# A change to a kernel

A Trainium2 kernel in raw Bass. Each change is traced through the code before it is run; then its result is given, and at the end why.

## The inputs

The reference program's inputs, by name, type and shape:

~~~text
x: float32 [64, 64, 256]
ctx_2048: float32 [64, 64, 256]
mask_BxS2_ff1: float32 [64, 64]
g_xattn: float32 [2]
g_ffn: float32 [2]
L0_xattn_Wq: float32 [64, 64]
L0_xattn_bq: float32 [64]
L0_xattn_Wk: float32 [64, 64]
L0_xattn_bk: float32 [64]
L0_xattn_Wv: float32 [64, 64]
L0_xattn_bv: float32 [64]
L0_xattn_Wo: float32 [64, 64]
L0_xattn_bo: float32 [64]
L0_ffn_router_w: float32 [256, 8]
L0_ffn_gate_proj: float32 [8, 256, 128]
L0_ffn_up_proj: float32 [8, 256, 128]
L0_ffn_down_proj: float32 [8, 128, 256]
L1_xattn_Wq: float32 [256, 256]
L1_xattn_bq: float32 [256]
L1_xattn_Wk: float32 [256, 256]
L1_xattn_bk: float32 [256]
L1_xattn_Wv: float32 [256, 256]
L1_xattn_bv: float32 [256]
L1_xattn_Wqf: float32 [64, 16]
L1_xattn_Wkf: float32 [64, 16]
L1_xattn_Wo: float32 [256, 256]
L1_xattn_bo: float32 [256]
L1_ffn_ln_w: float32 [256]
L1_ffn_ff_ln_w: float32 [256]
L1_ffn_wq: float32 [256, 2048]
L1_ffn_wk: float32 [256, 512]
L1_ffn_wv: float32 [256, 512]
L1_ffn_wo: float32 [2048, 256]
L1_ffn_wg: float32 [256, 16]
L1_ffn_w1: float32 [16, 256, 256]
L1_ffn_w3: float32 [16, 256, 256]
L1_ffn_w2: float32 [16, 256, 256]
~~~

## The kernel

This version passes the check below. Parts that the changes do not touch are left out, as marked.

~~~python
from contextlib import ExitStack
import numpy as np
import concourse.bass as bass
from concourse import mybir
fp32 = mybir.dt.float32
fp32r = mybir.dt.float32r
ALU = mybir.AluOpType
ACT = mybir.ActivationFunctionType
AX = mybir.AxisListType.X
BATCH, SEQ, DIM = 64, 64, 256
ROWS = BATCH * SEQ
PART = 128
# ... lines 13 to 23 left out
def past(eng, sem, count):
    if not (isinstance(count, int) and count <= 0):
        eng.wait_ge(sem, count)
# ... lines 27 to 42 left out
class Router:
# ... lines 44 to 126 left out
    def scale(self, act, g, row):
# ... lines 128 to 131 left out
        for i in range(self.GRP):
# ... lines 133 to 136 left out
            else:
                act.activation(self.rows[:, t, :], row(t), ACT.Copy, scale=self.rstd[:, i:i + 1]).then_inc(self.row_ready, 1)
# ... lines 139 to 145 left out
    def keep_turned(self, act, n, src, ht):
        act.wait_ge(self.t_ready, n + 1)
        past(act, self.s_ready, n // self.pieces)
        act.activation(ht, src, ACT.Copy).then_inc(self.ht_ready, 1)
# ... lines 150 to 159 left out
    def keep_scores(self, act, g, tiles, src):
# ... lines 161 to 163 left out
        act.activation(self.score[:, g * tiles:(g + 1) * tiles, 0:self.EXPERTS],
                       src.rearrange("p (t e) -> p t e", t=tiles), ACT.Copy).then_inc(self.score_out, 1)
# ... lines 166 to 189 left out
        mm = pe.matmul(ranks, self.tri[:], self.picked[:], start=True, stop=False)
# ... lines 191 to 194 left out
    def keep_ranks(self, act, src):
        act.wait_ge(self.rank_ready, 1)
        act.activation(self.kept[:], src[:, 0:self.EXPERTS * (self.n + 1)], ACT.Copy).then_inc(self.rank_out, 1)
# ... lines 198 to 237 left out
    def keep_map(self, act, src):
        act.wait_ge(self.map_ready, 1)
        act.activation(self.map_row[:], src[0:1, 0:self.blocks], ACT.Copy).then_inc(self.map_out, 1)
# ... lines 241 to 257 left out
            dve.tensor_tensor(same, self.key[:], self.top8[:, :, k:k + 1].to_broadcast([PART, n, E]), ALU.is_equal
                              ).then_inc(route, ticks.one())
            dve.wait_ge(route, ticks.n)
            dve.tensor_tensor(same, same, weight[:], ALU.mult).then_inc(route, ticks.one())
            dve.wait_ge(route, ticks.n)
            dve.tensor_reduce(self.wk[:, :, k], same, AX, ALU.add).then_inc(self.wk_ready, 1)
            dve.wait_ge(self.wk_ready, k + 1)
        dve.wait_ge(self.map_out, 1)
        dve.tensor_scalar_min(self.expert, self.map_row[:], float(E - 1)).then_inc(self.expert_ready, 1)
    def send(self, pool, first, last):
        to = self.c["moe_rows"][self.h]
        if first == 0:
            pool.wait_ge(self.idx_ready, 1)
        for n in range(first, min(last, self.n * self.TOP)):
            t, k = divmod(n, self.TOP)
            pool.indirect_dma_start(
                out=to, out_offset=bass.IndirectOffsetOnAxis(ap=self.slot[:, t, k:k + 1], axis=0),
                in_=self.rows[:, t, :], in_offset=None, bounds_check=self.blocks * PART - 1, oob_is_err=False
            ).then_inc(self.sent, 16)
    def tables(self, nc):
        made = lambda n, s, d: nc.dram_tensor(f"{self.stage}_{n}", s, d, kind="Internal").ap()
        self.out = self.c[self.stage + "_tables"] = (made("slots", (PART, self.n, self.TOP), U32),
                                                     made("weights", (PART, self.n, self.TOP), fp32),
                                                     made("block_experts", (1, self.blocks), U32))
    def leave(self, sp):
        sp.wait_ge(self.idx_ready, 1)
        sp.dma_start(self.out[0], self.slot).then_inc(self.saved, 16)
        sp.wait_ge(self.wk_ready, self.TOP)
        sp.dma_start(self.out[1], self.wk).then_inc(self.saved, 16)
        sp.wait_ge(self.expert_ready, 1)
        sp.dma_start(self.out[2], self.expert).then_inc(self.saved, 16)
    def finish(self, sp):
        sp.wait_ge(self.saved, 48)
        sp.wait_ge(self.sent, 16 * self.n * self.TOP)
CLEAR = 768
CLEARS, MORE = (16, 11), 5
def stage_softmax_attention(nc, x_in, x_out, ctx, c):
    HEADS, GROUPS, KC, T, HALF, PAIRS = 16, 4, 8, 256, 2, 8
    SPLIT = 3 * KC
    LOAD, RING, KEEP = 4, 16, 4
    ROUTED, STRETCH, SENDS = MOE_TILES["moe0"][0], 4, 4
    st = ExitStack()
    sb = lambda n, s, d=fp32: st.enter_context(nc.sbuf_tensor("soft_" + n, s, d))
    sem = lambda n: nc.alloc_semaphore("soft_" + n)
    with st:
        w_in = sb("w_in", [PART, 5, PART])
        w_out = sb("w_out", [PART, PART])
        cos_t, sin_t = sb("cos", [PART, 2 * T]), sb("sin", [PART, 2 * T])
        cols = sb("cols", [PART, 8])
        ident_f, ident = sb("ident_f", [PART, PART]), sb("ident", [PART, PART], fp32r)
        gate, shift = sb("gate", [PART, 1]), sb("shift", [PART, 1])
        half_neg = sb("half_neg", [PART, 1])
        blank = sb("blank", [PART, CLEAR // PART * DIM])
        xt, ct = sb("xt", [PART, RING, T]), sb("ct", [PART, RING, T])
        stats, mv = sb("stats", [PART, 6]), sb("mv", [PART, 2])
        var_eps, rstd, low = sb("var_eps", [PART, 1]), sb("rstd", [PART, 1]), sb("low", [PART, 1])
        xn = sb("xn", [PART, 2, T])
        by_cos, by_sin = sb("by_cos", [PART, 2 * T]), sb("by_sin", [PART, 2 * T])
        roped = sb("roped", [PART, 2 * T])
        parts = sb("parts", [PART, 2, 4, T], fp32r)
        rep = sb("rep", [PART, 4, GROUPS, 2 * T], fp32r)
        top = sb("top", [PART, 2, HALF, PART], fp32r)
        peak = sb("peak", [PART, 2, T], fp32r)
        vaug = sb("vaug", [PART, 4, HALF, HEADS, 32])
        prob = sb("prob", [PART, 4, 2, 2 * T])
        o_raw = sb("o_raw", [PART, 2, GROUPS, T])
        packed, sums = sb("packed", [PART, 2, T]), sb("sums", [PART, 2, T])
        rsum, on = sb("rsum", [PART, T]), sb("on", [PART, 2, T])
        y, xo = sb("y", [PART, 2, T]), sb("xo", [PART, KEEP, T])
# ... lines 327 to 334 stand in the diff
        last = moe_blocks(MOE_TILES["moe1"][1], 16, 4) * PART
        c["moe_ys"] = nc.dram_tensor("moe_ys", (last, DIM), fp32, kind="Internal").ap()
        blanks += [c["moe_ys"][last - (n + 1) * CLEAR:last - n * CLEAR, :] for n in range(MORE)]
        const_in, zeroed, gate_ready, shift_ready = sem("const_in"), sem("zeroed"), sem("gate"), sem("shift")
        ident_ready, rep_init, bias_mm = sem("ident"), sem("rep_init"), sem("bias_mm")
        x_in_s, c_in_s = ([sem(f"{n}{i}") for i in range(RING // LOAD)] for n in ("x", "c"))
        stats_ready, var_ready, rstd_ready, xn_ready = sem("stats"), sem("var"), sem("rstd"), sem("xn")
        low_ready = sem("low")
        qk_ready, qkrot_ready, v_ready = sem("qk"), sem("qkrot"), sem("v")
        cos_done, sin_done, roped_ready = sem("cosd"), sem("sind"), sem("roped")
        hi_ready, lo_ready, vaug_ready = sem("hi"), sem("lo"), sem("vaug")
        rep_in, peak_in = [sem(f"rep{i}") for i in range(4)], [sem(f"peak{i}") for i in range(2)]
        a_ready, a_done, peak_ready = sem("a"), sem("a_done"), sem("peak_out")
        b_ready, prob_ready, pv_done, o_out = sem("b"), sem("prob"), sem("pv"), sem("o_out")
        pack_in = [sem(f"pack{i}") for i in range(2)]
        rsum_ready, on_ready, wo_ready = sem("rsum"), sem("on"), sem("wo")
        y_ready, xo_ready = sem("y"), sem("xo")
        stored = [sem(f"stored{i}") for i in range(KEEP)]
        cleared = [sem(f"cleared{i}") for i in range(2)]
        route.tables(nc)
        NCONST = 6
        REP, PACK = 16 * 12, 16 * 8
        live = lambda n: 0 <= n < TILES
        routed = lambda n: 0 <= n < ROUTED
        RANK = ROUTED + 6
        every = range(-5, TILES + 3)
        def pair(k):
            return k // 2, (2 * (k % 2), 2 * (k % 2) + 1)
        with nc.Block() as block:
            @block.sync
            def _(sp):
                for dst, src in ((w_in, c["sa_w_in"]), (w_out, c["sa_w_out"]), (cos_t, c["sa_cos"]),
                                 (sin_t, c["sa_sin"]), (cols, c["sa_cols"]), (ident_f, c["ident"])):
                    sp.dma_start(dst[:], src).then_inc(const_in, 16)
                def load(m):
                    past(sp, xo_ready, LOAD * (m - 3))
                    past(sp, v_ready, LOAD * (m - 3))
                    at = slice(LOAD * (m % 4), LOAD * (m % 4) + LOAD)
                    for buf, src, done in ((xt, x_in, x_in_s), (ct, ctx, c_in_s)):
                        sp.dma_start(buf[:, at, :], src[LOAD * m:LOAD * (m + 1)].rearrange("t p d -> p t d")
                                     ).then_inc(done[m % 4], 16)
                load(0)
                load(1)
                route.load(sp)
                sp.wait_ge(zeroed, 6)
                for i in every:
                    if 0 <= i < len(blanks):
                        sp.dma_start(blanks[i].rearrange("(p r) d -> p (r d)", p=PART), blank[:]).then_inc(cleared[int(i >= CLEARS[0])], 16)
                    n = i + 3
                    if live(n):
                        sp.wait_ge(lo_ready, n + 1)
                        sp.wait_ge(hi_ready, n + 1)
                        sp.wait_ge(rep_init, 1)
                        past(sp, b_ready, 2 * PAIRS * (n - 3))
                        for j in range(4):
                            of = slice(32 * j, 32 * j + 32)
                            for row, which in ((0, slice(1, 4, 2)), (KC, slice(1, 3)), (2 * KC, slice(0, 4, 3))):
                                to = slice(32 * j + row, 32 * j + row + KC)
                                sp.dma_start(rep[to, n % 4, :, :].bitcast(fp32), parts[of, n % 2, which, :].bitcast(fp32)).then_inc(rep_in[n % 4], 16)
                    if live(i - 3):
                        sp.wait_ge(xo_ready, i - 2)
                        sp.dma_start(x_out[i - 3], xo[:, (i - 3) % KEEP, :]).then_inc(stored[(i - 3) % KEEP], 16)
                    if (i + 9) % LOAD == 0 and 2 <= (i + 9) // LOAD < TILES // LOAD:
                        load((i + 9) // LOAD)
                    n = i + 1
                    if live(n):
                        sp.wait_ge(peak_ready, n + 1)
                        for j in range(4):
                            at = 32 * j + SPLIT
                            sp.dma_start(rep[at:at + 1, n % 4, :, 0:T].bitcast(fp32), peak[4 * j:4 * j + 4, n % 2, :].bitcast(fp32)
# ... lines 405 to 412 left out
            def _(pool):
                pool.memset(half_neg[:], -0.5).then_inc(zeroed, 1)
                pool.memset(roped[:], 0.0).then_inc(zeroed, 1)
                pool.memset(blank[:], 0.0).then_inc(zeroed, 1)
                pool.memset(top[:].bitcast(fp32), 0.0).then_inc(zeroed, 1)
                pool.memset(vaug[:], 0.0).then_inc(zeroed, 1)
                pool.wait_ge(zeroed, 5)
                pool.memset(vaug[:, :, :, :, KC:2 * KC], 1.0).then_inc(zeroed, 1)
                pool.wait_ge(zeroed, 6)
                route.clear(pool)
                pool.wait_ge(rep_init, 1)
                for i in every:
                    t = i - 3
                    if live(t):
                        pool.wait_ge(y_ready, t + 1)
                        past(pool, stored[t % KEEP], 16 * (t // KEEP))
                        past(pool, route.row_ready, min(t - KEEP + 1, ROUTED))
                        pool.tensor_tensor(xo[:, t % KEEP, :], y[:, t % 2, :], xt[:, t % RING, :], ALU.add
                                           ).then_inc(xo_ready, 1)
                    n = i + 5
                    if live(n):
                        pool.wait_ge(var_ready, n + 1)
                        past(pool, xn_ready, n)
                        pool.tensor_tensor(rstd[:], var_eps[:], half_neg[:], ALU.pow).then_inc(rstd_ready, 1)
                    if routed(i - 4):
                        route.root(pool, i - 4)
                    t = i - 1
                    if live(t):
                        pool.wait_ge(o_out, GROUPS * (t + 1))
                        past(pool, on_ready, t - 1)
                        for j in range(4):
                            to = slice(32 * j, 32 * j + 32)
                            for row, dst in ((0, packed), (KC, sums)):
                                pool.dma_start(dst[to, t % 2, :], o_raw[32 * j + row:32 * j + row + KC, t % 2, :, :]
                                               ).then_inc(pack_in[t % 2], 16)
                    n = i + 4
                    if live(n):
                        pool.wait_ge(cos_done, 2 * (n + 1))
                        pool.wait_ge(sin_done, 2 * (n + 1))
                        past(pool, hi_ready, n)
                        past(pool, lo_ready, n)
                        pool.tensor_tensor(roped[:], by_cos[:], by_sin[:], ALU.add).then_inc(roped_ready, 1)
                        pool.wait_ge(hi_ready, n + 1)
                        pool.tensor_tensor(parts[:, n % 2, 0:4:2, :], roped[:].rearrange("p (n t) -> p n t", n=2),
                                           parts[:, n % 2, 1:4:2, :].bitcast(fp32), ALU.subtract).then_inc(lo_ready, 1)
                    if live(t):
                        pool.wait_ge(rsum_ready, t + 1)
                        past(pool, wo_ready, t - 1)
                        pool.tensor_tensor(on[:, t % 2, :], packed[:, t % 2, :], rsum[:], ALU.mult).then_inc(on_ready, 1)
                    if RANK + 1 < i < TILES:
                        if i == RANK + 2:
                            pool.wait_ge(cleared[0], 16 * CLEARS[0])
                        route.send(pool, SENDS * (i - RANK - 2), SENDS * (i - RANK - 1))
                route.send(pool, SENDS * (TILES - RANK - 2), 2 * ROUTED)
            @block.scalar
            def _(act):
                act.wait_ge(const_in, 16 * NCONST)
                act.wait_ge(zeroed, 6)
                act.activation(gate[:], cols[:, 6:7], ACT.Tanh).then_inc(gate_ready, 1)
                act.activation(rep[:].rearrange("p s g t -> p (s g) t"),
                               roped[:].unsqueeze(1).to_broadcast([PART, 4 * GROUPS, 2 * T]),
                               ACT.Identity, bias=cols[:, 5:6]).then_inc(rep_init, 1)
                def exp(i, k):
                    for h in range(2 if live(i) else 0):
                        act.wait_ge(b_ready, 2 * (PAIRS * i + k) + h + 1)
                        past(act, pv_done, GROUPS * i + k // 2 - 1)
                        act.activation(prob[:, k % 4, h, :], p_b[:, 2 * T * h:2 * T * (h + 1)], ACT.Exp).then_inc(prob_ready, 1)
                def keep(t, g):
                    if live(t):
# ... lines 482 to 488 stand in the diff
                    exp(i, 1)
                    exp(i, 2)
                    keep(i - 1, 3)
                    exp(i, 3)
                    if routed(i - 6):
                        route.keep_scores(act, i - 6, 1, p_x[0][:, T:T + 8])
                    exp(i, 4)
                    keep(i, 0)
                    exp(i, 5)
                    n = i + 5
                    if live(n):
                        act.wait_ge(low_ready, n + 1)
                        past(act, qkrot_ready, n - 1)
                        act.activation(xn[:, n % 2, :], xt[:, n % RING, :], ACT.Identity, bias=low[:], scale=rstd[:]
                                       ).then_inc(xn_ready, 1)
                    n = i + 1
                    if live(n) or live(i + 3):
                        act.wait_ge(v_ready, i + 4)
                    if live(n):
                        past(act, peak_in[n % 2], 64 * (n // 2))
                        act.activation(peak[0:HEADS, n % 2, :], p_x[0][0:HEADS, T:2 * T], ACT.Copy).then_inc(peak_ready, 1)
                    n = i + 3
                    if live(n):
                        past(act, pv_done, GROUPS * (n - 3))
                        act.activation(vaug[:, n % 4, :, :, 0:KC].rearrange("p c h k -> p (c h) k"),
                                       p_x[0][:, 0:T].rearrange("p (n k) -> p n k", k=KC), ACT.Copy).then_inc(vaug_ready, 1)
                    exp(i, 6)
                    keep(i, 1)
                    exp(i, 7)
                    if routed(i - 4):
                        route.scale(act, i - 4, lambda t: xo[:, t % KEEP, :])
                    if routed(i - 5):
                        route.keep_turned(act, i - 5, p_x[0][:, 0:T], turned[:])
                    if i == RANK:
                        route.keep_ranks(act, p_x[0])
                        route.exps(act, ROUTED // STRETCH)
                    if i == RANK + 1:
                        route.keep_map(act, p_x[0])
                    n = i + 4
                    if live(n):
                        act.wait_ge(roped_ready, n + 1)
                        past(act, rep_in[n % 4 - 2], REP * ((n - 2) // 4 + 1) if n >= 2 else 0)
                        act.activation(parts[:, n % 2, 1:4:2, :], roped[:].rearrange("p (n t) -> p n t", n=2), ACT.Copy
                                       ).then_inc(hi_ready, 1)
                    t = i - 2
                    if live(t):
                        act.wait_ge(wo_ready, t + 1)
                        if t == 0:
                            act.wait_ge(shift_ready, 1)
                        past(act, xo_ready, t - 1)
                        act.activation(y[:, t % 2, :], p_x[1][:, 0:T], ACT.Identity, bias=shift[:], scale=gate[:]
                                       ).then_inc(y_ready, 1)
            @block.vector
            def _(dve):
                dve.wait_ge(const_in, 16 * NCONST)
                dve.wait_ge(zeroed, 6)
                dve.tensor_copy(ident[:], ident_f[:]).then_inc(ident_ready, 1)
                route.prepare(dve)
                dve.wait_ge(gate_ready, 1)
                dve.wait_ge(bias_mm, 1)
                dve.tensor_scalar(shift[:], p_x[0][:, 7:8], cols[:, 4:5], gate[:], ALU.add, ALU.mult
                                  ).then_inc(shift_ready, 1)
                def rope(n, rotated):
                    if not live(n):
                        return
                    table, out, done = (sin_t, by_sin, sin_done) if rotated else (cos_t, by_cos, cos_done)
                    dve.wait_ge(qkrot_ready if rotated else qk_ready, n + 1)
                    past(dve, roped_ready, n)
                    for s in range(2):
                        b = 2 * s + int(rotated)
                        dve.scalar_tensor_tensor(out=out[:, s * T:(s + 1) * T], in0=p_x[1][:, s * T:(s + 1) * T],
                                                 scalar=cols[:, b:b + 1], in1=table[:, s * T:(s + 1) * T],
                                                 op0=ALU.add, op1=ALU.mult).then_inc(done, 1)
                def maxima(i, at):
                    n, k = (i + 1, at + 4) if at < 4 else (i + 2, at - 4)
                    if not live(n):
# ... lines 565 to 575 stand in the diff
                    maxima(i, 0)
                    if live(new):
                        dve.wait_ge(x_in_s[new // LOAD % 4], 16 * (new // RING + 1))
                        dve.bn_stats(stats[:], xt[:, new % RING, :]).then_inc(stats_ready, 1)
                        dve.wait_ge(stats_ready, 2 * new + 1)
                        dve.bn_aggr(mv[:], stats[:]).then_inc(stats_ready, 1)
                        dve.wait_ge(stats_ready, 2 * new + 2)
                        past(dve, rstd_ready, new)
                        dve.tensor_scalar_add(var_eps[:], mv[:, 1:2], EPS).then_inc(var_ready, 1)
                    if routed(i - 4):
                        dve.wait_ge(xo_ready, i - 3)
                        route.spread(dve, i - 4, lambda t: xo[:, t % KEEP, :])
                    maxima(i, 1)
                    rope(i + 4, False)
                    maxima(i, 2)
                    maxima(i, 3)
                    rope(i + 4, True)
                    maxima(i, 4)
                    if live(new):
                        dve.wait_ge(rstd_ready, new + 1)
                        dve.scalar_tensor_tensor(out=low[:], in0=mv[:, 0:1], scalar=-1.0, in1=rstd[:],
                                                 op0=ALU.mult, op1=ALU.mult).then_inc(low_ready, 1)
                    maxima(i, 5)
                    maxima(i, 6)
                    if routed(i - 4):
                        route.centre(dve, i - 4)
                    maxima(i, 7)
                    if routed(i - 6) and (i - 5) % STRETCH == 0:
                        route.choose(dve, i - 5 - STRETCH, STRETCH, i - 5)
                    if i == RANK - 1:
                        route.tally(dve)
                    if i == RANK + 1:
                        route.place(dve)
                    if i == RANK + 3:
                        route.weigh(dve)
                    t = i - 1
                    if live(t):
                        dve.wait_ge(pack_in[t % 2], PACK * (t // 2 + 1))
                        past(dve, on_ready, t)
                        dve.reciprocal(rsum[:], sums[:, t % 2, :]).then_inc(rsum_ready, 1)
            @block.tensor
            def _(pe):
                pe.wait_ge(const_in, 16 * NCONST)
                pe.matmul(p_x[0][:, 0:8], w_out[:], cols[:], start=True, stop=True).then_inc(bias_mm, 1)
                pe.wait_ge(ident_ready, 1)
                pe.wait_ge(shift_ready, 1)
                def both(i, k):
                    n, m = (i + 1, k + 4) if k < 4 else (i + 2, k - 4)
                    if live(i) and k == 0:
                        pe.wait_ge(peak_in[i % 2], 64 * (i // 2 + 1))
                    if live(n) and m == 0:
                        pe.wait_ge(rep_in[n % 4], REP * (n // 4 + 1))
                    for h in range(2):
# ... lines 629 to 635 stand in the diff
                                g, rows = pair(k)
                                of, at = slice(32 * rows[h], 32 * rows[h] + SPLIT + 1), T + c * PART
                                mm = pe.matmul(p_b[:, out], rep[of, i % 4, g, at:at + PART], rep[of, i % 4, g, 0:T],
                                               start=True, stop=True)
                                if c == HALF - 1:
                                    mm.then_inc(b_ready, 1)
# ... lines 642 to 648 stand in the diff
                def values(i, g):
                    if not live(i):
                        return
                    pe.wait_ge(prob_ready, 2 * (PAIRS * i + 2 * g + 2))
                    pe.wait_ge(vaug_ready, i + 1)
# ... lines 654 to 660 stand in the diff
                def project(n, rotated):
                    if not live(n):
                        return
                    r = int(rotated)
                    if rotated:
                        pe.wait_ge(cos_done, 2 * (n + 1))
                    else:
                        pe.wait_ge(xn_ready, n + 1)
                        pe.wait_ge(c_in_s[n // LOAD % 4], 16 * (n // RING + 1))
                        past(pe, sin_done, 2 * n)
                        past(pe, y_ready, n - 6)
                    pe.matmul(p_x[1][:, 0:T], w_in[:, r, :], xn[:, n % 2, :], start=True, stop=True)
                    pe.matmul(p_x[1][:, T:2 * T], w_in[:, 2 + r, :], ct[:, n % RING, :], start=True, stop=True
                              ).then_inc(qkrot_ready if rotated else qk_ready, 1)
                for i in every:
                    both(i, 0)
                    project(i + 4, False)
                    both(i, 1)
                    values(i - 1, 3)
                    if routed(i - 6):
                        route.grade(pe, i - 6, 1, p_x[0][:, T:T + 8], turned)
                    both(i, 2)
                    project(i + 4, True)
                    both(i, 3)
                    values(i, 0)
                    both(i, 4)
                    n, v = i + 1, i + 3
                    past(pe, vaug_ready, min(v, TILES))
                    past(pe, peak_ready, min(n, TILES))
                    past(pe, route.score_out, min(i - 5, ROUTED))
                    past(pe, route.ht_ready, min(i - 5, ROUTED))
                    if i > RANK:
                        pe.wait_ge(route.rank_out, 1)
                    if i > RANK + 1:
                        pe.wait_ge(route.map_out, 1)
                    mm = None
                    if live(n):
                        pe.wait_ge(a_done, 2 * PAIRS * (n + 1))
                        for tc in range(HALF):
                            mm = pe.matmul(p_x[0][:, T + tc * PART:T + (tc + 1) * PART], top[:, n % 2, tc, :], ident[:],
                                           start=True, stop=True)
                    if live(v):
                        for sc in range(HALF):
                            mm = pe.matmul(p_x[0][:, sc * PART:(sc + 1) * PART],
                                           ct[:, v % RING, sc * PART:(sc + 1) * PART], w_in[:, 4, :], start=True, stop=True)
                    if mm is not None:
                        mm.then_inc(v_ready, 1)
                    both(i, 5)
                    values(i, 1)
                    both(i, 6)
                    t = i - 2
                    if live(t):
                        pe.wait_ge(on_ready, t + 1)
                        past(pe, sin_done, 2 * min(i + 5, TILES))
                        past(pe, y_ready, t)
                        pe.matmul(p_x[1][:, 0:T], w_out[:], on[:, t % 2, :], start=True, stop=True).then_inc(wo_ready, 1)
                    both(i, 7)
                    if routed(i - 5) or i in (RANK, RANK + 1):
                        past(pe, vaug_ready, min(i + 4, TILES))
                        past(pe, peak_ready, min(i + 2, TILES))
                    if routed(i - 5):
                        route.turn(pe, i - 5, 1, p_x[0], ident_f[:])
                    if i == RANK:
                        route.rank(pe, p_x[0])
                    if i == RANK + 1:
                        route.map_blocks(pe, p_x[0], ident_f)
                    values(i, 2)
def _rows():
    r = np.arange(128)
    return (4 * (r % 4) + r // 32) * 8 + r // 4 % 8
def _tables():
# ... lines 732 to 737 left out
    of = _rows() % 8
    return {"sa_cos": np.concatenate([cos8[of] * s, cos8[of]], 1).astype(f),
            "sa_sin": np.concatenate([sin8[of] * s, sin8[of]], 1).astype(f)}
# ... lines 741 to 751 left out
    for r, at in enumerate(rows):
# ... lines 753 to 762 left out
CHUNK = 512
CHUNKS = ROWS // CHUNK
def stage_experts(nc, name, x_in, x_out, w_gate, w_up, w_down, c, EXPERTS, HIDDEN, TOP, norm, skip=None):
    KC = DIM // PART
# ... lines 767 to 774 left out
    NEW = COUNT[1]
    GRP = 4
    GROUPS = NEW // GRP
# ... lines 778 to 789 left out
    with st:
        def sb(n, s, d=fp32, of=st):
            return of.enter_context(nc.sbuf_tensor(f"{name}_{n}", s, d))
# ... lines 793 to 797 left out
        at = sb("at", [PART, 2, MC, PART])
        with ExitStack() as early:
            raw = sb("raw", [PART, RAWS, KC, W2], of=early)
        with ExitStack() as early:
            x_new, ht = sb("x_new", [PART, NEW, DIM], of=early), sb("ht", [PART, GRP * DIM], of=early)
# ... lines 803 to 815 left out
        bank = lambda n: st.enter_context(nc.psum_tensor(f"{name}_{n}", [PART, CHUNK], fp32))
        p_t, p_gu, p_at, p_y = ([bank(f"{n}{i}") for i in range(2)] for n in ("pt", "pgu", "pat", "py"))
        const_in, gate_ready, table_in = sem("const_in"), sem("gate"), sem("table")
        x_in_s = [sem(f"x{g}") for g in range(GROUPS)]
# ... lines 820 to 832 left out
        behind = lambda b, first: next((g for g in range(GROUPS) if b == first + 3 * g), None)
        MEASURE, SCALE, TURN, GRADE, CHOOSE = (EXPERTS - 1 + i for i in (0, 1, 2, 4, 5))
        RANK = CHOOSE + 3 * GROUPS
# ... lines 836 to 839 left out
        with nc.Block() as block:
            @block.sync
            def _(sp):
# ... lines 843 to 864 left out
                for b in range(-3, ALL):
# ... lines 866 to 871 left out
                    if b + 3 == EXPERTS:
                        sp.wait_ge(wlo_ready, EXPERTS)
                        for g in range(GROUPS):
# ... lines 875 to 899 left out
            def _(pool):
                route.clear(pool)
                for g in range(GROUPS):
# ... lines 903 to 932 left out
            def _(act):
# ... lines 934 to 941 left out
                def high(e):
                    act.wait_ge(raw_in[e % RAWS], 32 * (e // RAWS + 1))
                    if norm == "layer":
                        act.activation(w_hi[:, e, :, :], raw[:, e % RAWS, :, :], ACT.Copy).then_inc(whi_ready, KC)
                    else:
                        for k in range(KC):
                            act.activation(w_hi[:, e, k, :], raw[:, e % RAWS, k, :], ACT.Copy, scale=route.norm_w[:, k:k + 1]
                                           ).then_inc(whi_ready, 1)
                def routing(b):
# ... lines 951 to 960 left out
                    if b == RANK:
                        route.keep_ranks(act, p_y[b % 2])
                        route.exps(act, GROUPS)
                    if b == MAP:
                        route.keep_map(act, p_y[b % 2])
                for b in range(-2, ALL + 2):
                    if b + 2 < EXPERTS:
                        high(b + 2)
                    if b + 2 < ALL:
                        act.wait_ge(xt_mm, b + 3)
                        past(act, gu_mm, b + 1)
                        act.activation(xt_hi[:, b % 2, :, :], p_t[b % 2][:, 0:DIM].rearrange("p (k t) -> p k t", k=KC),
                                       ACT.Copy).then_inc(xhi_ready, 1)
# ... lines 974 to 978 left out
                    if 0 <= b < ALL:
                        act.wait_ge(at_mm, b + 1)
                        past(act, y_mm, b - 1)
                        act.activation(at[:, b % 2, :, :], p_at[b % 2][:, 0:HIDDEN].rearrange("p (m t) -> p m t", m=MC),
                                       ACT.Copy).then_inc(at_ready, 1)
# ... lines 984 to 991 left out
            def _(dve):
# ... lines 993 to 1003 left out
                def routing(b):
# ... lines 1005 to 1011 left out
                    if g is not None:
                        route.choose(dve, GRP * g, GRP, g + 1)
                        if g == GROUPS - 1:
# ... lines 1015 to 1070 left out
            def _(pe):
                pe.wait_ge(const_in, 32)
                pe.wait_ge(table_in, 48)
                def routing(b):
                    bank = p_y[b % 2]
                    for i in range(2):
                        g = behind(b, TURN + i)
                        if g is not None:
                            past(pe, y_ready, b - 1)
                            route.turn(pe, GRP * g + 2 * i, 2, bank, ident[:])
                    g = behind(b, GRADE)
                    if g is not None:
                        past(pe, y_ready, b - 1)
                        route.grade(pe, g, GRP, bank, ht)
                    if b == RANK:
                        past(pe, y_ready, b - 1)
                        route.rank(pe, bank)
                    if b == MAP:
                        past(pe, y_ready, b - 1)
                        route.map_blocks(pe, bank, ident)
# ... lines 1091 to 1167 left out
def stage_linear_attention(nc, x_in, x_out, ctx, c):
    KC, TPC, HEADS, HC, F = 2, CHUNK // PART, 16, 16, 64
    PAIRS, HALF = HEADS // 2, 4
# ... lines 1171 to 1175 left out
    with st:
# ... lines 1177 to 1190 left out
        qf = sb("qf", [PART, 2, PAIRS, CHUNK])
        kf = sb("kf", [PART, 2, HEADS * F])
        vb = sb("vb", [PART, 2, PAIRS, 2, 2, E])
        kv = sb("kv", [PART, 2, PAIRS, 2, 2, E])
        den, rden = sb("den", [PART, HALF, 2]), sb("rden", [PART, HALF, 2])
        on, o_t = sb("on", [PART, 2, DIM]), sb("o_t", [PART, 2, DIM])
        xr, y, xo = sb("xr", [PART, 2, DIM]), sb("y", [PART, DIM]), sb("xo", [PART, 2, DIM])
        bank = lambda n: st.enter_context(nc.psum_tensor(f"la_{n}", [PART, CHUNK], fp32))
        p_t, p_k, p_v, p_kv, p_q, p_y = (bank(n) for n in ("ptt", "pk", "pv", "pkv", "pq", "py"))
        p_p = [bank(f"pp{i}") for i in range(2)]
# ... lines 1201 to 1228 left out
        TRANSPOSE, QK, QF = (1, TPC, 1), (5, 4, 2), (0, PAIRS, 2)
        with nc.Block() as block:
# ... lines 1231 to 1276 left out
            def _(act):
                act.wait_ge(const_in, 16 * 7)
                act.activation(w_hi[:], raw, ACT.Copy).then_inc(whi_ready, 1)
                act.activation(gate[:], cols[:, 4:5], ACT.Tanh).then_inc(gate_ready, 1)
                def chunk_step(ch):
                    new = ch.plus(1)
                    for t in range(TPC):
                        r = Row(ch, t - 1)
                        for half in range(2):
                            if r.live:
# ... lines 1287 to 1289 left out
                                act.activation(kv[0:F, r.slot, HALF * half:HALF * half + HALF, :, 0, :],
                                               p_kv[0:F, 0:HALF * 2 * E].rearrange("p (a b e) -> p a b e", a=HALF, b=2),
                                               ACT.Copy).then_inc(kv_low, 1)
                            for m in due(t, half, *TRANSPOSE) if live(new) else ():
                                act.wait_ge(t_ready, TPC * new.n + m + 1)
                                act.activation(t_hi[:, new.slot, :, :, m * PART:(m + 1) * PART],
                                               p_t[:].rearrange("p (x k t) -> p x k t", x=2, k=KC), ACT.Copy
# ... lines 1297 to 1301 left out
                            for m in due(t, half, *QF) if live(ch) else ():
                                act.wait_ge(qf_mm, PAIRS * ch.n + m + 1)
                                act.activation(qf[:, ch.slot, m, :], p_p[m % 2][:], ACT.Relu).then_inc(qf_ready, 1)
                        r = Row(ch, t - 3)
                        if r.live:
                            act.wait_ge(ot_mm, r.n + 1)
                            past(act, y_mm, r.n - 1)
                            act.activation(o_t[:, r.slot, :], p_y[:, 0:DIM], ACT.Copy).then_inc(ot_ready, 1)
                program(act, chunk_step)
            @block.vector
            def _(dve):
# ... lines 1313 to 1332 left out
                def chunk_step(ch):
                    new = ch.plus(1)
                    for t in range(TPC):
                        now, r1, r2, r4 = Row(ch, t), Row(ch, t - 1), Row(ch, t - 2), Row(ch, t - 4)
                        for half in range(2):
# ... lines 1338 to 1342 left out
                            if r1.live:
# ... lines 1344 to 1346 left out
                                dve.tensor_copy(kv[F:PART, r1.slot, HALF * half:HALF * half + HALF, :, 1, :],
                                                p_kv[F:PART, 0:HALF * 2 * E].rearrange("p (a b e) -> p a b e", a=HALF, b=2)
                                                ).then_inc(kv_high, 1)
                            if now.live and half == 0:
                                dve.wait_ge(v_mm, now.n + 1)
                                for b in range(2):
                                    p = slice(64 * b, 64 * b + 64)
                                    dve.tensor_tensor(vb[p, now.slot, :, :, b, 0:HC],
                                                      p_v[p, 0:DIM].rearrange("p (a h e) -> p a h e", a=PAIRS, h=2),
                                                      bv[p].rearrange("p (a h e) -> p a h e", a=PAIRS, h=2), ALU.add
# ... lines 1357 to 1381 left out
                            if r2.live:
# ... lines 1383 to 1386 left out
                                sums = p_q[:, 0:HALF * 2 * E].rearrange("p (a h e) -> p a h e", a=HALF, h=2)
# ... lines 1388 to 1391 left out
                                dve.tensor_tensor(on[:, r2.slot, half * PART:(half + 1) * PART].rearrange("p (a h e) -> p a h e", a=HALF, h=2),
                                                  sums[:, :, :, 0:HC], rden[:].unsqueeze(3).to_broadcast([PART, HALF, 2, HC]),
# ... lines 1394 to 1396 left out
            def _(pe):
# ... lines 1398 to 1412 left out
                def chunk_step(ch):
                    new = ch.plus(1)
                    for t in range(TPC):
                        now, r1, r2, r3, r4 = (Row(ch, t - d) for d in range(5))
                        for half in range(2):
# ... lines 1418 to 1425 left out
                            if r1.live:
# ... lines 1427 to 1431 left out
                                for a in range(HALF):
                                    pair = HALF * half + a
# ... lines 1434 to 1457 left out
                            for m in due(t, half, *QF) if live(ch) else ():
                                if m >= 2:
                                    pe.wait_ge(qf_ready, PAIRS * ch.n + m - 1)
                                at = WFQ + (m % HALF) * PART
                                products(p_p[m % 2][:], [(w_hi[:, at:at + PART], w_lo[:, at:at + PART],
                                                          qk_hi[:, ch.slot, m // HALF, :],
                                                          qk_lo[:, ch.slot, m // HALF, :])]).then_inc(qf_mm, 1)
                            for m in due(t, half, *QK) if live(new) else ():
                                if m == 0:
                                    pe.wait_ge(tlo_ready, TPC * (new.n + 1))
                                if m < 2:
                                    past(pe, qf_ready, PAIRS * new.n)
# ... lines 1470 to 1479 left out
                            if r2.live:
                                if half == 0 and r2.t == 0:
                                    pe.wait_ge(qf_ready, PAIRS * (r2.ch.n + 1))
# ... lines 1483 to 1485 left out
                                for a in range(HALF):
                                    pair = HALF * half + a
# ... lines 1488 to 1523 left out
QHEADS, KVHEADS, HD, RQ = 32, 8, 64, 4
def stage_causal_attention(nc, x_in, z_out, c):
    KC, PAIRS, TPC, M5 = 2, 4, CHUNK // PART, RQ + 1
# ... lines 1527 to 1530 left out
    UNITS = CHUNKS * PAIRS
    STEPS = 2 * UNITS
    SPC = 2 * PAIRS
# ... lines 1534 to 1536 left out
    with st:
# ... lines 1538 to 1556 left out
        bank = lambda n, w=1: st.enter_context(nc.psum_tensor(f"ca_{n}", [PART, w * CHUNK], fp32))
        p_s, p_p, p_t = bank("ps", 2), bank("pp"), bank("p_t")
        p_o, p_y = [bank(f"po{i}") for i in range(2)], [bank(f"py{i}") for i in range(2)]
# ... lines 1560 to 1613 left out
        with nc.Block() as block:
# ... lines 1615 to 1695 left out
            def _(act):
                act.wait_ge(const_in, 16 * NCONST)
                for n in range(PIECES):
                    cuts = scaled(n)
                    for i, (lo, hi, k) in enumerate(cuts):
                        op = act.activation(w_hi[:, n * PIECE + lo:n * PIECE + hi], raw[:, n * PIECE + lo:n * PIECE + hi], ACT.Copy,
# ... lines 1702 to 1704 left out
                def fetch(u, m):
# ... lines 1706 to 1709 left out
                    act.activation(q_f[:, p % 2, :], p_p[:], ACT.Copy).then_inc(qf_ready, 1)
                def turned(n, t):
                    if live(n):
                        act.wait_ge(pt_mm, 2 * n + t + 1)
                        past(act, pv_ready, n)
                        act.activation(pt[:, t, :], p_t[:], ACT.Copy).then_inc(pt_ready, 1)
                for n in steps:
# ... lines 1717 to 1729 left out
                    if j < 2 and 0 <= ch < CHUNKS:
                        for t in (2 * j, 2 * j + 1):
# ... lines 1732 to 1735 left out
                            act.activation(v[:, t, :], p_p[:], ACT.Copy).then_inc(v_ready, 1)
                    new = fresh(n, 4)
                    if new is not None:
                        for h, turned_rows in enumerate((p_t, p_p)):
                            act.wait_ge(t_ready, 2 * new + h + 1)
                            act.activation(ht_hi[:, :, 2 * h * PART:(2 * h + 2) * PART],
                                           turned_rows[:].rearrange("p (k t) -> p k t", k=KC), ACT.Copy).then_inc(hthi_ready, 1)
                    if live(n - 1):
                        for rho in range(2):
                            act.wait_ge(pv_ready, n)
                            past(act, y_ready, n - 1)
                            act.activation(ot_hi[:, rho:RQ:2, :].rearrange("p r (t q) -> p r t q", t=2),
                                           p_o[rho][:].rearrange("p (t r q) -> p r t q", t=2, r=2), ACT.Copy
                                           ).then_inc(othi_ready, 1)
                    new = fresh(n, 3)
                    if new is not None:
# ... lines 1752 to 1754 left out
                        for t in range(TPC):
                            act.activation(hn[:, t, :], z[:, new % ZB, t, :], ACT.Copy, scale=rstd[:, t:t + 1]
# ... lines 1757 to 1773 left out
            def _(dve):
# ... lines 1775 to 1829 left out
                for n in steps:
# ... lines 1831 to 1896 left out
                    if live(n - 1):
                        for rho in range(2):
                            dve.wait_ge(othi_ready, 2 * (n - 1) + rho + 1)
                            at = ot_hi[:, rho:RQ:2, :].rearrange("p r (t q) -> p r t q", t=2)
                            dve.tensor_tensor(ot_lo[:, rho:RQ:2, :].rearrange("p r (t q) -> p r t q", t=2),
                                              p_o[rho][:].rearrange("p (t r q) -> p r t q", t=2, r=2), at.bitcast(fp32),
                                              ALU.subtract).then_inc(otlo_ready, 1)
            @block.tensor
            def _(pe):
# ... lines 1906 to 1912 left out
                def project(u, m):
                    p = M5 * u + m
                    ch, kp = u // PAIRS, u % PAIRS
# ... lines 1916 to 1932 left out
                def project_values(ch, t):
                    if t % 2 == 0:
                        pe.wait_ge(qf_ready, M5 * (PAIRS * ch + 2) + (0, 3)[t // 2])
# ... lines 1936 to 1981 left out
                def values(n):
# ... lines 1983 to 1985 left out
                    ch, kp = u // PAIRS, u % PAIRS
# ... lines 1987 to 1991 left out
                    for t in range(2):
                        for b in range(2):
                            for rho in range(2):
                                for s in range(2):
                                    rows, at = slice(HD * rho, HD * rho + HD), (2 * kp + s) * HD
                                    quarter = lambda a: a.rearrange("p (t r b q) -> p t r b q", t=2, r=2, b=2)
                                    mm = pe.matmul(quarter(p_o[rho][HD * s:HD * s + HD, :])[:, t, :, b, :],
# ... lines 1999 to 2002 left out
                def project_out(n, t):
# ... lines 2004 to 2006 left out
                    ch, kp = u // PAIRS, u % PAIRS
# ... lines 2008 to 2012 left out
                    mm = products(p_y[h][:, t * DIM:(t + 1) * DIM],
# ... lines 2014 to 2016 left out
                                  start=(kp == 0 and t == 0), stop=(kp == PAIRS - 1 and t == 1))
                    if t == 1:
                        mm.then_inc(y_ready, 1)
                for n in steps:
# ... lines 2021 to 2040 left out
                    if new is not None:
                        pe.wait_ge(hn_ready, TPC * (new + 1))
                        past(pe, pt_ready, 2 * n)
                        past(pe, qf_ready, M5 * PAIRS * new)
# ... lines 2045 to 2053 left out
                    if r is not None:
                        past(pe, pt_ready, 2 * n)
                        pe.wait_ge(qf_ready, M5 * (PAIRS * (r + 2) + 1))
# ... lines 2057 to 2119 left out
~~~

## The check

Each version is built for the chip and then run in the instruction-level simulator with its race detector on. The run must end, and the outputs must be finite and agree with the reference within bounds. A version can fail by a data race, a semaphore race, a deadlock, NaN or inf, wrong values, a read of memory that it has not written, or a refusal by the build. The simulator fills memory that was never written with NaN and refuses most reads of bytes that still belong to an earlier tile.

## Change 1, to the kernel above

~~~diff
--- before.py
+++ after.py
@@ -327,8 +327,10 @@
         turned = sb("turned", [PART, T])
         route = Router(nc, st, "soft", "moe0", 0, c, 8, 2, "layer", 1)
         ps = lambda n, w: st.enter_context(nc.psum_tensor("soft_" + n, [PART, w], fp32))
-        p_a, p_b = ps("pa", 4 * T), ps("pb", 4 * T)
-        p_o, p_x = ([ps(f"{n}{i}", 2 * T) for i in range(2)] for n in ("po", "px"))
+        p_a, p_b = ps("pa", 6 * T), ps("pb", 4 * T)
+        p_both = ps("po", 2 * T)
+        p_o = [p_both[:, 0:T], p_both[:, T:2 * T]]
+        p_x = [ps(f"px{i}", 2 * T) for i in range(2)]
         moe_rows = c["moe_rows"] = [nc.dram_tensor(f"moe_rows{h}", (n * CLEAR, DIM), fp32, kind="Internal").ap()
                                     for h, n in enumerate(CLEARS)]
         blanks = [rows[n * CLEAR:(n + 1) * CLEAR, :] for rows, count in zip(moe_rows, CLEARS) for n in range(count)]
@@ -482,7 +484,7 @@
                         act.wait_ge(pv_done, GROUPS * t + g + 1)
                         if g == 0:
                             past(act, pack_in[t % 2], PACK * (t // 2))
-                        act.activation(o_raw[:, t % 2, g, :], p_o[g % 2][:, 0:T], ACT.Copy).then_inc(o_out, 1)
+                        act.activation(o_raw[:, t % 2, g, :], p_o[g % 2], ACT.Copy).then_inc(o_out, 1)
                 for i in every:
                     exp(i, 0)
                     keep(i - 1, 2)
@@ -565,11 +567,12 @@
                         return
                     g, rows = pair(k ^ 1)
                     for h, j in enumerate(rows):
+                        bank = (2 * (PAIRS * n + k) + h) % 3
                         dve.wait_ge(a_ready, 2 * (PAIRS * n + k) + h + 1)
                         if k == h == 0:
                             past(dve, peak_ready, n - 1)
                         heads = top[:, n % 2, :, 0:HEADS].rearrange("p c (j g) -> p j c g", g=GROUPS)
-                        dve.tensor_reduce(heads[:, j, :, g], p_a[:, 2 * T * h:2 * T * (h + 1)].rearrange("p (c s) -> p c s", c=HALF),
+                        dve.tensor_reduce(heads[:, j, :, g], p_a[:, 2 * T * bank:2 * T * (bank + 1)].rearrange("p (c s) -> p c s", c=HALF),
                                           AX, ALU.max).then_inc(a_done, 1)
                 for i in every:
                     new = i + 5
@@ -629,7 +632,7 @@
                         if live(i):
                             past(pe, prob_ready, 2 * (PAIRS * i + k) + h - 1)
                         if live(n):
-                            past(pe, a_done, 2 * (PAIRS * n + m) + h - 1)
+                            past(pe, a_done, 2 * (PAIRS * n + m) + h - 2)
                         for c in range(HALF):
                             out = slice((2 * h + c) * T, (2 * h + c + 1) * T)
                             if live(i):
@@ -642,7 +645,8 @@
                             if live(n):
                                 g, rows = pair(m ^ 1)
                                 of, at = slice(32 * rows[h], 32 * rows[h] + SPLIT), c * PART
-                                mm = pe.matmul(p_a[:, out], rep[of, n % 4, g, at:at + PART], rep[of, n % 4, g, T:2 * T],
+                                bank = (2 * (PAIRS * n + m) + h) % 3
+                                mm = pe.matmul(p_a[:, (2 * bank + c) * T:(2 * bank + c + 1) * T], rep[of, n % 4, g, at:at + PART], rep[of, n % 4, g, T:2 * T],
                                                start=True, stop=True)
                                 if c == HALF - 1:
                                     mm.then_inc(a_ready, 1)
@@ -654,7 +658,7 @@
                     past(pe, o_out, GROUPS * i + g - 1)
                     for sc in range(HALF):
                         for j in range(4):
-                            mm = pe.matmul(p_o[g % 2][32 * j:32 * j + 32, 0:T], vaug[:, i % 4, sc, 4 * g + j, :],
+                            mm = pe.matmul(p_o[g % 2][32 * j:32 * j + 32, :], vaug[:, i % 4, sc, 4 * g + j, :],
                                            prob[:, (2 * g + j // 2) % 4, j % 2, sc * T:(sc + 1) * T],
                                            start=(sc == 0), stop=(sc == HALF - 1), tile_position=(0, 32 * j))
                     mm.then_inc(pv_done, 1)
~~~

### Trace

1. The hunks in order.
 - Hunk 1: `p_a` grows from `4 * T` to `6 * T`. `p_o` stops being two tensors of `2 * T` and becomes two halves of one tensor, `p_both`, of `2 * T`. `p_x` keeps its two tensors.
 - Hunk 2: `keep` on ScalarE reads `p_o[g % 2]` with no slice.
 - Hunk 3: `maxima` on VectorE reads `p_a` at `bank = (2 * (PAIRS * n + k) + h) % 3`.
 - Hunk 4: the `a_done` wait in `both` goes from `+ h - 1` to `+ h - 2`.
 - Hunk 5: the `both` matmul writes `p_a` at the rotating bank.
 - Hunk 6: `values` writes `p_o[g % 2][32 * j:32 * j + 32, :]`.

2. Space in PSUM. T = 256, so `6 * T` is 1536 fp32 = 6144 bytes, three banks. `p_b` is 1024 fp32, two banks. `p_both` is 512 fp32, one bank. The two `p_x` tensors take one bank each. The sum is 3 + 2 + 1 + 2 = 8 banks, exactly the 16 KiB per partition. The old sum was 2 + 2 + 2 + 2 = 8. It fits.

3. Shapes and legality. `p_both[:, 0:T]` is an access pattern [128, 256], and `[32 * j:32 * j + 32, :]` of it is [32, 256], the same shape as the old `0:T` slice. The old `keep` operand was also [128, 256]. The column tile 32j still equals the output's start partition. For `p_a`, the largest slice is bank 2, c = 1: columns 5T to 6T, within the tensor. Each matmul writes 256 columns inside one bank. Nothing here is refused.

4. The rotation of `p_a`. Number the scores s = 2 * (8n + m) + h. The producer uses bank s % 3 and waits `past(pe, a_done, s - 2)`.
 - First trips: s = 0, 1, 2 use banks 0, 1, 2 and wait for -2, -1 and 0, all skipped.
 - s = 3 uses bank 0 again and waits for `a_done` 1, which is the reduce of s = 0.
 - Middle trip: s = 20 uses bank 2 and waits for 18, so reduces 0 to 17 are done. The bank's last user was s = 17.
 - Last trip: s = 16 * 32 - 1 = 511, taking TILES as 4096 / 128 = 32, uses bank 1 and waits for 509, so reduces 0 to 508 are done. The last user was 508.

 Does VectorE number them alike? In `maxima`, `n, k = (i + 1, at + 4) if at < 4 else (i + 2, at - 4)` is the same map as `n, m` in `both`, and it reads the same expression modulo 3 after `a_ready` reaches s + 1. Producer and consumer agree on tile pair and bank. The first c = 0 and c = 1 matmuls share a bank with `start=True` each; the second clears bits but no data, and neither accumulates later. A looser wait adds no cycle either. The p_a hunks hold.

5. The new sharing in `p_both`. Both halves lie in one 2 KiB bank. Per the Trainium skill's PSUM page, two engines on one bank and quadrant at once collide even on disjoint columns. Question: can `values` for group g + 1 (PE writes half (g + 1) % 2) run while `keep` for group g (ScalarE reads half g % 2) runs? The only consumer wait in `values` is

 `past(pe, o_out, GROUPS * i + g - 1)`

 With `o_out` counting one per group, values(i, 1) waits for 4i + 0, which covers groups up to (i - 1, 3). It does not cover keep(i, 0), whose completion makes `o_out` 4i + 1. So this wait lets the previous group's read still be in flight. It was written for two separate banks.

6. Whether some other wait orders them. Take i = 10, g = 1.
 - ScalarE order: `exp(i, 4)`, `keep(i, 0)`, `exp(i, 5)`. After exp(10, 4), `prob_ready` is 2 * (80 + 4) + 2 = 170. keep(10, 0) waits `pv_done` 41, already given by values(10, 0), then reads columns 0 to 255.
 - PE order: `values(i, 0)`, `both(i, 4)`, the `v_ready` matmuls, `both(i, 5)`, `values(i, 1)`. both(10, 5) waits for `prob_ready` 169 at h = 0 and 170 at h = 1. Both are met by exp(10, 4), before keep(10, 0).
 - values(10, 1) waits `prob_ready` 2 * (80 + 4) = 168, `vaug_ready` 11 and `o_out` 40. All can be met with keep(10, 0) unfinished.
 - The waits before the `v_ready` matmuls are `vaug_ready` 13, `peak_ready` 11, `score_out` and `ht_ready`; each concerns ScalarE work of iteration 9 or an earlier point. `a_done` concerns VectorE, whose reduces wait on PE only. None covers keep(10, 0).

 So after exp(10, 4) signals, ScalarE proceeds to keep(10, 0) while PE proceeds through four matmuls to values(10, 1), which writes all four quadrants of the same bank. Nothing orders the two.

7. The other three pairs.
 - values(i, 2) comes after both(i, 7), which needs `prob_ready` 16i + 14, through exp(i, 6); keep(i, 1) follows exp(i, 6). Same gap.
 - values(i - 1, 3) comes after both(i, 1), needing exp(i, 0); keep(i - 1, 2) follows exp(i, 0). Same gap.
 - values(i, 0) comes after both(i, 3), needing exp(i, 2); keep(i - 1, 3) follows exp(i, 2). Same gap.

 Already at i = 0 the pair keep(0, 0) against values(0, 1) appears: `o_out` must reach only 0, so `past` skips the wait.

8. Accumulation in the shared bank. values(i, 1) starts with `start=(sc == 0)` in quadrant j, which clears the bits of the whole bank there. Group 0's sums in the other half were completed before, by PE program order, and data is not cleared. For each j, sc = 1 adds to its own columns after its own start. No partial sum is lost, so the values themselves would be right in sequence.

9. Comparison with the other shared bank, `p_x[0]`: its PE writes wait for both `vaug_ready` and `peak_ready`, whichever half they touch, so the printed waits there guard by bank. The `p_o` wait lacks this.

10. Weighing. No deadlock, no refusal and no uninitialised read were found: `p_a` is sound. The fault met first is the unordered PE write and ScalarE read in one PSUM bank, open from the first tile on in every iteration. The forecast is a data race reported as a PSUM bank conflict.

Verdict before the run: it fails with a data race (chance of passing: 6 in 100).

### Result

The version failed with a data race.

~~~text
PsumBankConflict: PSUM bank conflict (core 0): PE WRITE(soft_po) and the earlier Activation READ(soft_po) both use PSUM bank 5, partitions 0-31, and nothing orders them: the earlier instruction is Activation instruction #26 and engine PE is only synchronized with Activation instructions through #25.
Prior Instruction I-1935 : ACT Activation wait:S[soft_pv]>=1 out=[dt.float32@soft_o_raw_set:[[2048, 128], [1, 256]]] in=[dt.float32@soft_po_set:[[512, 128], [1, 256]], 0, 1, 0] func=ActivationFunctionType.Copy  update:S[soft_o_out]++1
Current Instruction I-6455 :  PE Matmult wait:S[soft_vaug]>=1 out=[dt.float32@soft_po_set+256:[[512, 32], [1, 256]]] in=[dt.float32@soft_prob_set+2048:[[4096, 128], [1, 256]], dt.float32@soft_vaug_set+128:[[4096, 128], [1, 32]]] start_tensor_calc=True stop_tensor_calc=False tile_size=(128, 32) tile_position=(0, 0) 
~~~

## Trying a fix

Steps 5 to 7 found this fault: Activation #26 is `keep(0, 0)` reading `soft_po`, and the PE write at `soft_po+256` is `values(0, 1)`, whose skipped `o_out` wait leaves bank 5 unordered. The repair must wait for every earlier group's read; one wait mends all four pairs.

~~~diff
--- before.py
+++ after.py
@@ -656,5 +656,5 @@
                     pe.wait_ge(prob_ready, 2 * (PAIRS * i + 2 * g + 2))
                     pe.wait_ge(vaug_ready, i + 1)
-                    past(pe, o_out, GROUPS * i + g - 1)
+                    past(pe, o_out, GROUPS * i + g)
                     for sc in range(HALF):
                         for j in range(4):
~~~

Before group 4i + g is written, `o_out` now reaches 4i + g, so every earlier read of the bank is over. The risk is a cycle: `values(i, 1)` waits for `keep(i, 0)`, which needs only `values(i, 0)`, `both(i, 4)` and older packing; the other three groups follow the same pattern. PSUM stays at eight banks. A looser `a_done` wait could still expose an ordering in left-out lines, but none is visible. Chance of passing: 91 in 100.

The patched version passed the check.

The run confirms that the wait for 4i + g ends the race; the patched version was not run on a chip. It cures the fault and gives up the overlap of one group's copy with the next group's matmuls, so the second half buys none.

The forecast's "needs only" and "same pattern" are false: ScalarE reaches `keep(i, 0)` only after the earlier waits of its queue, such as `act.wait_ge(roped_ready, n + 1)` of the iteration before, and it reaches `keep(i, 1)` only after `act.wait_ge(low_ready, n + 1)` and `act.wait_ge(v_ready, i + 4)`.

## Why change 1 failed

The PSUM page of the Trainium skill gives the deciding rule: a bank × quadrant needs ordering between two engines even when they touch disjoint columns. In the kernel before the change each of the two buffers was its own bank, and a lag of two groups sufficed.

A chip would be harmed if the two overlap: the page measures a collision error and wrong data for colliding readers. No chip run is shown.

The trace in hindsight. Steps 5 to 7 decided it. Three statements are false, none deciding.

Step 6: "whose reduces wait on PE only" is false, since `maxima` has `past(dve, peak_ready, n - 1)`; at n = 12 that is 11, reached in iteration 9.

Step 6: "ScalarE work of iteration 9 or an earlier point" is false for `score_out`: the count 5 comes from `keep_scores` at i = 10, still before `keep(10, 0)`.

Step 9: "its PE writes wait for both" is false for the bias matmul into `p_x[0][:, 0:8]`, which waits only for `const_in`. `grade`'s own waits are left out.

Step 4 took TILES as 32 from a line not printed. The patched version keeps the `p_a` rotation, and its pass shows that the simulator raised no objection to it.

To carry over. When two PSUM buffers are merged into halves of one 2 KiB bank, recount every producer's waits: unless another ordering already does so, one of them must cover the other engine's read of the neighbouring half in the quadrants that the producer writes. Here a lag of two groups has to become a lag of one.
